# A change to a kernel

A Trainium2 kernel in raw Bass. Each change is traced through the code before it is run; then its result is given, and at the end why.

## The inputs

The reference program's inputs, by name, type and shape:

~~~text
x: float32 [6250, 256]
src: int32 [206250]
dst: int32 [206250]
L0_gnn_W: float32 [256, 256]
L0_gnn_att_src: float32 [4, 64]
L0_gnn_att_dst: float32 [4, 64]
L0_gnn_bias: float32 [256]
L0_ffn_ln_w: float32 [256]
L0_ffn_ln_b: float32 [256]
L0_ffn_W: float32 [256, 256]
L0_ffn_b: float32 [256]
~~~

## The kernel

This version passes the check below. Parts that the changes do not touch are left out, as marked.

~~~python
import itertools
import concourse.bass as bass
from concourse import mybir
from contextlib import ExitStack
F32 = mybir.dt.float32
I32 = mybir.dt.int32
I16 = mybir.dt.int16
U32 = mybir.dt.uint32
U16 = mybir.dt.uint16
BF16 = mybir.dt.bfloat16
ALU = mybir.AluOpType
ACT = mybir.ActivationFunctionType
AX = mybir.AxisListType
N, C, H, HID = 6250, 256, 4, 64
E_IN = 206250
P = 128
NT = -(-N // P)
# ... lines 18 to 43 left out
QT = 7
NQ = NT // QT
assert NQ * QT == NT
# ... lines 47 to 50 left out
ITERS = 30
CH = 2
NC = -(-NT // CH)
SHORT = NT - (NC - 1) * CH
assert CH == 2 and SHORT == 1
FT = [0, 4, 8, 14, 21, 28, 35, 42, NT]
NF = len(FT) - 1
FRONT = 3
JOIN = FT[FRONT] // CH
assert FT[FRONT] == CH * JOIN
OWN_ACT = [2, 2, 3]
assert all(b - a == QT for a, b in zip(FT[FRONT:], FT[FRONT + 1:]))
HS = 100.0
class Plan:
    def __init__(self, fetch, pace, below, share, norm, own, scale, step, mean, root, ready, every):
        n = QT
        self.at = dict(fetch=(fetch, pace, n), below=(below, 1, 1), share=(share, 1, 1), norm=(norm, 1, 1), own=(own, step, n),
                       scale=(scale, step, n), join=(scale + 1, step, n), both=(scale + 2, step, n),
                       spread=(scale + 3, step, n), mean=(mean, 1, 1), root=(root, 1, 1), ready=(ready, every, n))
    def last(self, stage):
        first, every, count = self.at[stage]
        return first + every * (count - 1)
PLANS = {FRONT: Plan(-QT, 1, 3, 9, 7, 13, 9, 3, 32, 37, 39, 1)}
for b in range(FRONT + 1, NF):
    q = 24 + 80 * (b - FRONT - 1)
    PLANS[b] = Plan(q, 8, q + 54, q + 62, q + 63, q + 70, q + 70, 11, q + 141, q + 148, q + 151, 3)
def due(q, stage):
    for b, plan in PLANS.items():
        first, every, count = plan.at[stage]
        i = q.n - first
        if 0 <= i < every * count and i % every == 0:
            return b, i // every
    return None
def ready_at(j):
    t = min(CH * j + CH, NT) - 1
    if t < FT[FRONT - 1]:
        return 0
    if t < FT[FRONT]:
        return THIRD
    b = (t - FT[FRONT]) // QT + FRONT
    first, every, _ = PLANS[b].at["ready"]
    return first + every * (t - FT[b]) + 1
ALL = ITERS * NC
FAR0, EARLY = 42, 48
ROUND, APART, WIDE, THIRD = FT[FRONT - 1] // CH, JOIN, 10, 4
FAVOUR = 8
def passes():
    left, last, made = [ITERS] * NC, [-ALL] * NC, []
    for q in range(ALL):
# ... lines 100 to 104 left out
        last[j] = q
# ... lines 106 to 112 left out
RT, RX, RV, G3 = 3, 5, 15, 3
assert RV % G3 == 0 and FAR0 % G3 == 0 and ALL % G3 == 0
FAR = [q >= FAR0 and q % 3 != 2 and j != NC - 1 for q, j in enumerate(ORDER)]
def tally(marks):
    return list(itertools.accumulate(int(m) for m in marks))
def ring_tally(marks, ring):
    seen, of = [0] * ring, []
    for q, m in enumerate(marks):
        seen[q % ring] += int(m)
        of.append(seen[q % ring])
    return of
NEARS = tally(not f for f in FAR)
FARS = tally(FAR)
SENT = ring_tally(FAR, RT)
TURNED = ring_tally(FAR, RX)
ROOTS = [q + 1 if q < FAR0 else FAR0 + (q - FAR0) // G3 + 1 for q in range(ALL)]
BEHIND = 2
# ... lines 130 to 136 stand in the diff
def stores():
    at, free = {}, 0
    for q, j in sorted((q, j) for j, q in SEEN.items()):
        step = q + BEHIND + 6
        if q < ALL - WIDE:
            step = max(step, free)
            free = step + SPACED
        at[step] = j
    assert len(at) == NC
    return at
STORES = stores()
class At:
    def __init__(self, n):
        self.n = n
        self.runs = 0 <= n < ALL
        if self.runs:
            self.j, self.far = ORDER[n], FAR[n]
            self.w = SHORT if self.j == NC - 1 else CH
            self.u, self.v, self.t, self.x = n % RX, n % RV, n % RT, NEARS[n] % 2
    def late(self, lag):
        return [At(q) for q in range(self.n - 6, self.n + 6) if 0 <= q < ALL and q + lag(q) == self.n]
    def on(self, d):
        return At(self.n + d)
class Chain:
    def __init__(self, eng, sem):
        self.eng, self.sem, self.base, self.n, self.reg = eng, sem, 0, 0, 0
    def add(self, ins):
        self.n += 1
        return ins.then_inc(self.sem, 1)
    def mark(self):
        return self.base + self.n
    def wait(self, mark=None):
        self.eng.wait_ge(self.sem, self.reg + (self.mark() if mark is None else mark))
def turns(eng, count, body, chain=None, written=1):
# ... lines 171 to 173 left out
    if written == count:
# ... lines 175 to 178 left out
    with eng.Fori(written, count) as i:
# ... lines 180 to 182 left out
    if chain:
        assert chain.n == per
        chain.base, chain.n, chain.reg = chain.base + per * (count - written), 0, 0
def back(i, u, lag, ring):
    turns_back = (max(lag - u, 0) + ring - 1) // ring
    if isinstance(i, int) and i < turns_back:
        return None
    return i - turns_back, u - lag + turns_back * ring
def schedule(stages, ring):
    def body(i):
        for u in range(ring):
            for stage, lag in stages:
                at = back(i, u, lag, ring)
                if at:
                    stage(*at)
    return body
def drain(stages, ring, steps):
    for extra in range(max(lag for _, lag in stages)):
        for stage, lag in stages:
            if lag > extra:
                k = steps + extra - lag
                stage(k // ring, k % ring)
def part_tiles(b):
    return b * QT, (b + 1) * QT
def wait_count(eng, sem, count):
    if isinstance(count, int) and count <= 0:
        return
    eng.wait_ge(sem, count)
def node_rows(ap, t0, t1):
    pieces = []
    for p0, p1 in ((0, FULL // 16 * 16), (FULL // 16 * 16, FULL)):
        pieces.append((p0, p1, t0, t1, ap[p0 * NT:p1 * NT, :].rearrange("(p i) c -> p i c", i=NT)[:, t0:t1, :]))
    n = min(max(REST - t0, 0), t1 - t0)
    if n:
        pieces.append((FULL, P, t0, t0 + n, ap[FULL * NT + t0:FULL * NT + t0 + n, :].rearrange("(a i) c -> a i c", a=1)))
    return pieces
def build(nc, x, src, dst, gW, att_src, att_dst, gbias, ln_w, ln_b, fW, fb, out):
# ... lines 220 to 227 left out
    with ExitStack() as ctx:
        sb = lambda name, shape, dt=F32: ctx.enter_context(nc.sbuf_tensor(name, shape, dt))
        sem = lambda name: ctx.enter_context(nc.semaphore(name))
        res = dict(
            ident=sb("ident", [P, P]),
            ones=sb("ones", [P, P]),
            X=sb("X", [P, NT, C]),
            half_neg=sb("half_neg", [P, NT]),
            bst=sb("bst", [P, NT, 6]),
            mv=sb("mv", [P, NT, 2]),
            ve=sb("ve", [P, NT]),
            rstd=sb("rstd", [P, NT]),
            nmr=sb("nmr", [P, NT]),
# ... lines 241 to 246 left out
            WT=sb("WT", [P, 2, C]),
            b100=sb("b100", [P, C]),
# ... lines 249 to 272 left out
def attention(nc, sem, res, dram, x, src, dst, gW, att_src, att_dst, gbias, ln_w, ln_b, fW, fb):
    ident, ones, X, mv, rstd, ve = (res[n] for n in ("ident", "ones", "X", "mv", "rstd", "ve"))
    bst, half_neg, adsum, eself = (res[n] for n in ("bst", "half_neg", "adsum", "eself"))
# ... lines 276 to 281 left out
    with ExitStack() as ctx:
# ... lines 283 to 290 left out
        HROW = 2 * QT * ROW
        assert HROW + RL * SB // 2 <= 2 * T * ROW
        hrow = early[:, 0:HROW].rearrange("p (a t f) -> p a t f", a=2, t=QT)
# ... lines 294 to 308 left out
        first = sb("first", [P, 1])
# ... lines 310 to 325 left out
        assert CW + JB * 512 // 2 + 4 * P + C <= SUMS * T
# ... lines 327 to 329 left out
        gbb = flat1[:, SUMS * T - C:SUMS * T]
        ends = [0, *itertools.accumulate((2 * C, 2 * WID, 2 * WID, 2 * C, 4 * C))]
# ... lines 332 to 335 left out
        lnwb = sb("lnwb", [P, C])
        lnbb = sb("lnbb", [P, C])
        brow = sb("brow", [P, ROW])
        fWs = sb("fWs", [P, 2, C])
        fWr = sb("fWr", [P, 2, C])
# ... lines 341 to 360 left out
        psum = ctx.enter_context(nc.psum_tensor("psum", [P, 8 * 512], F32))
        bank = [psum[:, i * 512:(i + 1) * 512] for i in range(8)]
# ... lines 363 to 365 left out
        ps_fill = [psum[:, n * 2048:n * 2048 + CW] for n in range(2)]
        assert SUMS * T <= 7 * 512
        ps_m, ps_w = psum[:, 0:SUMS * T].rearrange("p (h f t) -> p h f t", h=H, t=T), bank[7][:, 0:H * L]
# ... lines 369 to 437 left out
        def gathered(eng, k):
            for q in range(FLY):
                eng.wait_ge(s_g[q], 16 * (((k + 1) * T - q + FLY - 1) // FLY))
        def sync_prepare(sp):
# ... lines 442 to 447 left out
            for b in range(NQ):
                if b == REST // QT:
                    sp.wait_ge(s_xpad, 1)
                for p0, p1, t0, t1, rows in node_rows(x, *part_tiles(b)):
                    sp.dma_start(X[p0:p1, t0:t1, :], rows).then_inc(s_x[b], 16)
# ... lines 453 to 462 left out
            for b in range(NQ):
                sp.wait_ge(s_hrow, (b + 1) * QT)
                sp.dma_start(haug.rearrange("(p i) c -> p i c", i=NT)[:, b * QT:(b + 1) * QT, :],
# ... lines 466 to 481 left out
        def scalar_prepare(act):
# ... lines 483 to 496 left out
            def copy_x(t):
# ... lines 498 to 500 left out
                nc.scalar.activation(xT[:, t % 2, :, :], ps_xt[t % 2][:, 0:C].rearrange("p (k n) -> p k n", k=2),
                                     ACT.Copy).then_inc(s_xtc, 1)
            def logits(t):
                act.wait_ge(s_h, t + 1)
                act.wait_ge(s_rstd, t + 1)
                nc.scalar.activation(adsum[:, t, :], ps_h[t % HB][:, ROW:WID], ACT.Copy, scale=rstd[:, t:t + 1]).then_inc(s_adsum, 1)
# ... lines 507 to 520 left out
        def scalar_attend(act):
            def resets(k):
                u = k % R
                return nc.scalar.activation(by_head(reset[:, u, 0:H * L])[:, :, 1:L],
                                            ZC[:, k * T:(k + 1) * T].unsqueeze(1).to_broadcast([P, H, T]), ACT.Copy)
            def keeps(k):
                wait_count(act, s_sums, H * (k - 1))
                nc.scalar.activation(keep[:, k % 2, :, 1:T], KEEP[:, k * T + 1:(k + 1) * T].unsqueeze(1).to_broadcast([P, HR, T - 1]),
# ... lines 529 to 562 left out
        def gpsimd_prepare(pool):
# ... lines 564 to 572 left out
            g.memset(X[96:P, REST:NT, :], 0.0).then_inc(s_xpad, 1)
# ... lines 574 to 576 left out
            ch.wait()
            g.memset(nullrow[:, SUMS:ROW], NEG).then_inc(s_pads, 1)
            ch.add(g.memset(half_neg[:, :], -0.5))
# ... lines 580 to 589 left out
            def root(b):
                t0, t1 = b * QT, (b + 1) * QT
                pool.wait_ge(s_stats, b + 1)
                ch.wait()
                g.tensor_tensor(rstd[:, t0:t1], ve[:, t0:t1], half_neg[:, t0:t1], ALU.pow).then_inc(s_rstd, QT)
            for i in range(NS):
                find_row(i)
                if i >= QT + 2 and (i - 2) % QT == 0:
                    root((i - 2) // QT - 1)
# ... lines 599 to 626 left out
        def vector_prepare(dve):
# ... lines 628 to 641 left out
            ch.wait()
# ... lines 643 to 645 left out
            v.tensor_copy(first[:, :], D[:, 0:1])
            ch.add(v.tensor_copy(lasts[:, :], D[:, SB - 1:CW:SB]))
            ch.wait()
            for j in range(4):
                last = v.tensor_scalar(lastd[:, j, :], ident[:, :], lasts[:, j:j + 1], None, ALU.mult)
            last.then_inc(s_lastd, 1)
            v.tensor_copy(D16[:, :], D[:, :]).then_inc(s_d16, 1)
            v.tensor_copy(first_idx[:, :], first[:, :])
            dve.wait_ge(s_in, 16 * 4)
            for k in range(2):
                for a in range(2):
                    last = v.tensor_tensor(wprod[:, k, a, :], W[:, k, :], attb[:, a, :], ALU.mult)
            ch.add(last)
            ch.wait()
            for k in range(2):
                for a in range(2):
                    last = v.tensor_reduce(W2[:, k, SUMS + a * H:SUMS + (a + 1) * H],
                                           wprod[:, k, a, :].rearrange("p (h f) -> p h f", h=H),
                                           axis=AX.X, op=ALU.add)
# ... lines 665 to 670 left out
            ch.wait()
# ... lines 672 to 679 left out
            def stats(t):
                b = t // QT
                if t % QT == 0:
                    dve.wait_ge(s_x[b], 48 if t < REST else 32)
                ins = v.bn_stats(bst[:, t, :], X[:, t, :])
                if t % QT == QT - 1:
                    ch.add(ins)
                    ch.wait()
                    t0, t1 = b * QT, (b + 1) * QT
                    for t in range(t0, t1):
                        last = v.bn_aggr(mv[:, t, :], bst[:, t, :])
                    ch.add(last)
                    ch.wait()
                    v.tensor_scalar(ve[:, t0:t1], mv[:, t0:t1, 1], EPS, None, ALU.add).then_inc(s_stats, 1)
            def rows(t):
                b = t // QT
                dve.wait_ge(s_adsum, t + 1)
                if b >= 2 and t % QT == 0:
                    dve.wait_ge(s_hst[b % 2], 16 * (b // 2))
                v.scalar_tensor_tensor(out=hrow[:, b % 2, t % QT, :], in0=ps_h[t % HB][:, 0:ROW], scalar=rstd[:, t:t + 1],
                                       in1=brow[:, :], op0=ALU.mult, op1=ALU.add).then_inc(s_hrow, 1)
            dve.wait_ge(s_colsum, 1)
            for k in range(2):
                last = v.scalar_tensor_tensor(out=W2c[:, k, :], in0=ps_b[:, 0:WID], scalar=-1.0 / C, in1=W2[:, k, :],
                                              op0=ALU.mult, op1=ALU.add)
            last.then_inc(s_center, 1)
            for t in range(QT):
                stats(t)
            LAG = 40
            for t in range(NT + LAG):
                if t < NS:
                    count_edges(t)
                if t + QT < NT:
                    stats(t + QT)
                if t == NS - 1:
                    dve.wait_ge(s_cnt2, NS)
                    ch.add(v.scalar_tensor_tensor(out=begin[:, :], in0=sign1[:, :], scalar=SB / 2.0, in1=cnt2[:, :],
                                                  op0=ALU.mult, op1=ALU.add))
                    ch.wait()
                    ch.add(v.tensor_scalar(begin[:, :], begin[:, :], SB * (NSB / 2.0), None, ALU.add))
                    ch.wait()
# ... lines 721 to 724 left out
                    ch.wait()
                    ch.add(v.tensor_tensor(where[:, :, :], where[:, :, :], some[:, :].unsqueeze(1).to_broadcast([P, 2, NT]), ALU.mult))
                    ch.wait()
# ... lines 728 to 730 left out
                    ch.wait()
# ... lines 732 to 736 left out
            ch.add(v.tensor_scalar(junk[:, :], D[:, :], first[:, :], 0.0, ALU.is_equal, ALU.add, accum_out=e1[:, :]))
            ch.wait()
            v.tensor_scalar(ZC[:, :], KEEP[:, :], -1.0, -NEG, ALU.add, ALU.mult).then_inc(s_init, 1)
            ch.add(v.scalar_tensor_tensor(out=e1[:, :], in0=part[:, :], scalar=float(CW), in1=e1[:, :],
                                          op0=ALU.mult, op1=ALU.add))
            ch.wait()
            v.tensor_scalar(e1_idx[:, :], e1[:, :], -1.0, None, ALU.add)
            ch.add(v.tensor_scalar(meq[:, :], ps_last[:, 3 * P:4 * P], first[:, :], None, ALU.is_equal))
            ch.wait()
            ch.add(v.tensor_tensor(meq[:, :], meq[:, :], tri[:, :], ALU.mult))
            ch.wait()
            v.tensor_scalar(maskneg[:, :], meq[:, :], -1.0, -NEG, ALU.add, ALU.mult)
            v.scalar_tensor_tensor(out=eself[:, :, :], in0=adsum[:, :, H:2 * H], scalar=SLOPE, in1=adsum[:, :, H:2 * H],
                                   op0=ALU.mult, op1=ALU.max)
            dve.wait_ge(s_wf, 16 * 4)
            for k in range(2):
                v.tensor_tensor(fWr[:, k, :], fWs[:, k, :], lnwb[:, :], ALU.mult)
                last = v.tensor_tensor(wprod[:, k, 0, :], fWs[:, k, :], lnbb[:, :], ALU.mult)
            ch.add(last)
            ch.wait()
            v.tensor_reduce(rowmean[:, :], fWr[:, :, :], axis=AX.X, op=ALU.add)
            ch.add(v.tensor_reduce(bcol[:, :], wprod[:, :, 0, :], axis=AX.X, op=ALU.add))
            ch.wait()
            v.tensor_scalar(rowmean[:, :], rowmean[:, :], 1.0 / C, None, ALU.mult)
            ch.add(v.tensor_tensor(bcol[:, :], bcol[:, :], fbc[:, :], ALU.add))
            ch.wait()
            for k in range(2):
                v.tensor_scalar(fWr[:, k, :], fWr[:, k, :], rowmean[:, k:k + 1], HS, ALU.subtract, ALU.mult)
                last = v.tensor_scalar(bdiag[:, k, :], ident[:, :], bcol[:, k:k + 1], HS, ALU.mult, ALU.mult)
            last.then_inc(s_center, 1)
            dve.wait_ge(s_wt, 1)
            for a in range(2):
                v.tensor_copy(WT[:, a, :], ps_xt[a][:, 0:C])
            ch.add(v.tensor_copy(b100[:, :], ps_b[:, 0:C]))
# ... lines 771 to 773 left out
            for h in range(H):
                dve.wait_ge(s_head, h + 1)
                v.tensor_tensor_scan(AD[:, h, :], KEEP[:, :], ps_fill[h % 2], 0.0, ALU.mult, ALU.add).then_inc(s_fill, 1)
        def vector_attend(dve):
# ... lines 778 to 780 left out
            def logit_sum(k):
# ... lines 782 to 787 left out
                done["z"] = ch.mark()
            def logit_leaky(k):
                u = k % R
                ch.wait(done["z"])
                ch.add(v.scalar_tensor_tensor(out=by_head(lz[:, u, :])[:, :, 1:L], in0=z[:, k % 2, :, :], scalar=SLOPE,
                                              in1=z[:, k % 2, :, :], op0=ALU.mult, op1=ALU.max))
                done["lz"] = ch.mark()
            def max_forward(k):
                u = k % R
                ch.wait(done["lz"])
# ... lines 798 to 800 left out
                done["fw"] = ch.mark()
            def max_backward(k):
                u = k % R
                ch.wait(done["fw"])
# ... lines 805 to 807 left out
                done["bm"] = ch.mark()
            def below_max(k):
                u = k % R
                ch.wait(max(done["bm"], done["msg"]))
                v.tensor_tensor(el[:, k % 2, :], lz[:, u, :], bm[:, u, :], ALU.subtract).then_inc(s_el, 1)
                v.tensor_copy(by_head(lz[:, (u + 1) % R, :])[:, :, 0:1], by_head(bm[:, u, :])[:, :, T:L])
            def messages(k):
                u = k % R
                dve.wait_ge(s_w, k + 1)
                for h in range(H):
                    wait_count(dve, s_sums, H * (k - 1) + h + 1)
                    w = by_head(ps_w)[:, h, 1:L].unsqueeze(2).to_broadcast([P, T, HR])
                    last = v.tensor_tensor(ps_m[:, h, :, :].rearrange("p f t -> p t f"), G[:, u, :, h * HR:(h + 1) * HR], w, ALU.mult)
                ch.add(last)
                done["msg"] = ch.mark()
            def carry_in(k):
                ch.wait(done["msg"])
                dve.wait_ge(s_sums, H * k)
                for h in range(H):
                    first = ps_m[:, h, :, 0:1]
                    last = v.scalar_tensor_tensor(out=first, in0=RS[:, (k - 1) % 2, h, :, T - 1:T], scalar=decay[:, k % R, h:h + 1],
                                                  in1=first, op0=ALU.mult, op1=ALU.add)
                ch.add(last)
                done["msg"] = ch.mark()
            def sums_of(k, h):
                if h == 0:
                    ch.wait(done["msg"])
                    wait_count(dve, s_rows, k - 1)
                v.tensor_tensor_scan(RS[:, k % 2, h, :, :].rearrange("p f t -> p (f t)"), keep[:, k % 2, :, :].rearrange("p f t -> p (f t)"),
                                     ps_m[:, h, :, :].rearrange("p f t -> p (f t)"), 0.0, ALU.mult, ALU.add).then_inc(s_sums, 1)
# ... lines 838 to 851 left out
        def tensor_prepare(pe):
# ... lines 853 to 860 left out
            def transposes(t):
                if t % QT == 0:
                    pe.wait_ge(s_x[t // QT], 48 if t < REST else 32)
                if t >= 2:
                    pe.wait_ge(s_xtc, t - 1)
                for k in range(2):
                    last = nc.tensor.transpose(ps_xt[t % 2][:, k * P:(k + 1) * P], X[:, t, k * P:(k + 1) * P], ident[:, :])
# ... lines 868 to 918 left out
        def vector_fix(dve):
# ... lines 920 to 923 left out
            for h in range(H):
                last = v.tensor_scalar(tdiag[:, h, :], ident[:, :], tail[:, SUMS + h:SUMS + h + 1], None, ALU.mult)
            last.then_inc(s_tdiag, 1)
            dve.wait_ge(s_trow, 1)
            ch.add(v.tensor_tensor(tm, ps_trow.rearrange("p (h q) -> p h q", h=H),
                                   maskneg[:, :].unsqueeze(1).to_broadcast([P, H, P]), ALU.add))
            ch.wait()
            v.tensor_reduce(tmax, tm, axis=AX.X, op=ALU.max).then_inc(s_tmax, 1)
            dve.wait_ge(s_tmax, 1)
            v.tensor_tensor(tm, tm, tmax.unsqueeze(2).to_broadcast([P, H, P]), ALU.subtract).then_inc(s_tlog, 1)
            dve.wait_ge(s_e1, 16)
            ch.add(v.tensor_tensor(emax, tmax, last_row[:, SUMS:ROW], ALU.max))
            ch.wait()
# ... lines 937 to 940 left out
            v.tensor_tensor(heads(fixed), heads(last_row), escale[:, 0, :].unsqueeze(2).to_broadcast([P, H, HR]), ALU.mult)
            dve.wait_ge(s_tsum, 1)
            ch.add(v.tensor_tensor(heads(earlier), heads(ps_tsum), escale[:, 1, :].unsqueeze(2).to_broadcast([P, H, HR]), ALU.mult))
            ch.wait()
# ... lines 945 to 971 left out
def scan_ffn(nc, sem, res, dram, out, s_merged):
    ident, mv, rstd, nmr, ve, bst, half_neg = (res[n] for n in ("ident", "mv", "rstd", "nmr", "ve", "bst", "half_neg"))
    X, WT, b100, eself, end_idx = (res[n] for n in ("X", "WT", "b100", "eself", "end_idx"))
    haug, sums = dram["haug"], dram["sums"]
    with ExitStack() as ctx:
        sb = lambda name, shape, dt=F32: ctx.enter_context(nc.sbuf_tensor(name, shape, dt))
        Hs = sb("Hs", [P, NT, C])
        own = sb("own", [P, 2, QT, ROW])
        S = sb("S", [P, 2, QT, ROW])
        th, h1, hs = (sb(n, [P, RT, CH * C]) for n in ("th", "h1", "hs"))
        h2, h2T = (sb(n, [P, RX, CH * C]) for n in ("h2", "h2T"))
        turned = nc.dram_tensor("turned", (RX, P, 2 * CH * C), U16).ap()
        apart = sb("apart", [P, 2, 2, QT, H])
        share = sb("share", [P, 2, 2, QT, H])
        spare = sb("spare", [P, 1])
        den = sb("den", [P, 2, QT, H])
        part = sb("partw", [P, 2, 2, QT, H])
        cst = sb("cst", [P, RV, CH, 9])
        cmv = sb("cmv", [P, RV, CH, 2])
        rs = sb("rs", [P, RV, CH])
        nmean = sb("nmean", [P, NT])
        psum = ctx.enter_context(nc.psum_tensor("ps", [P, 8 * 512], F32))
        assert FT[1] * C == 2 * 512 == (FT[2] - FT[1]) * C and (FT[3] - FT[2]) * C == 3 * 512
        ps_sum = [psum[:, n * 512:m * 512] for n, m in ((4, 6), (6, 8), (0, 3))]
        ps_g = [psum[:, n * 512:(n + 1) * 512] for n in (3, 7, 0, 1, 2)]
        ps_x = [psum[:, n * 512:(n + 1) * 512] for n in (4, 5)]
        ps_m = psum[:, 6 * 512:6 * 512 + C]
        ps_part = psum[:, 6 * 512 + C:6 * 512 + C + 2 * QT * H].rearrange("p (b i h) -> p b i h", b=2, h=H)
        s_own = [sem(f"s_own{b}") for b in range(NF)]
        s_S = [sem(f"s_S{q}") for q in range(FLY)]
        s_below = sem("s_below")
        s_share = sem("s_share")
        s_part = sem("s_part")
        s_ownw = sem("s_ownw")
        s_ownt = sem("s_ownt")
        s_weighted = sem("s_weighted")
        s_joined = sem("s_joined")
        s_taken = sem("s_taken")
        s_scaled = sem("s_scaled")
        s_agg = sem("s_agg")
        s_added = sem("s_added")
# ... lines 1013 to 1021 stand in the diff
        s_xp = sem("s_xp")
        s_h2T = sem("s_h2T")
        s_prod = sem("s_prod")
        s_dffn = sem("s_dffn")
        s_bn = sem("s_bn")
        s_pffn = sem("s_pffn")
        s_split = sem("s_split")
        s_sent = [sem(f"s_sent{n}") for n in range(RT)]
        s_turned = [sem(f"s_turned{n}") for n in range(RX)]
# ... lines 1031 to 1036 stand in the diff
            for q in range(ALL + after):
                step(At(q))
        def pieces(b):
            n = FT[b + 1] - FT[b]
            if b == FRONT - 1:
                return [(0, QT - n // 2, 0, n // 2), (1, QT - n // 2, n // 2, n)]
            if b == FRONT:
                return [(0, 0, 0, FT[1]), (1, 0, FT[1], n)]
            return [(b % 2, 0, 0, n)]
        def tiles_before(b):
            return QT * (b - FRONT)
        def sync(sp):
            def own_rows(b):
                t0, t1 = FT[b:b + 2]
                sp.dma_start(own[:, b % 2, 0:t1 - t0, :], haug.rearrange("(p i) c -> p i c", i=NT)[:, t0:t1, :]).then_inc(s_own[b], 16)
            def send(q):
# ... lines 1053 to 1061 left out
            def store(j):
                sp.wait_ge(s_fin, FINISHED[j])
                for p0, p1, t0, t1, rows in node_rows(out, j * CH, min((j + 1) * CH, NT)):
                    sp.dma_start(rows, X[p0:p1, t0:t1, :]).then_inc(s_out, 16)
                    parts[0] += 1
            sp.wait_ge(s_merged, 16)
            for b in range(FRONT + 2):
# ... lines 1069 to 1073 left out
            def own_row(b, i):
                t = FT[b] + i
# ... lines 1076 to 1078 left out
            for b in range(FRONT + 2, NF):
                first, every, count = PLANS[b - 2].at["join"]
                for i in range(count):
                    loads[first + every * i + 4] = b, i
            def step(p):
                if p.runs and p.far:
                    send(p)
                q = p.on(-1)
                if q.runs and q.far:
# ... lines 1088 to 1094 left out
        def gpsimd(pool):
# ... lines 1096 to 1098 left out
            def end_row(b, i):
                t = FT[b] + i
                wait_count(pool, s_S[t % FLY], 16 * (t // FLY))
                if b == FRONT and i in (0, FT[1]):
                    pool.wait_ge(s_scaled, 1 if i == 0 else 2)
                if b == FRONT + 1 and i == 0:
                    pool.wait_ge(s_scaled, FRONT)
                if b == FRONT + 1 and i < FT[1]:
                    pool.wait_ge(s_weighted, i + 1)
                if i == 0 and b >= FRONT + 2:
                    pool.wait_ge(s_weighted, tiles_before(b - 1))
                n, slot, first, _ = next(piece for piece in pieces(b) if piece[2] <= i < piece[3])
                pool.indirect_dma_start(out=S[:, n, slot + i - first, :], out_offset=None, in_=sums[:, :],
                                        in_offset=bass.IndirectOffsetOnAxis(ap=end_idx[:, t:t + 1], axis=0),
                                        ).then_inc(s_S[t % FLY], 16)
            def roots(b):
                t0, t1 = FT[b:b + 2]
                pool.wait_ge(s_x1var, b + 1)
                ch.add(g.tensor_tensor(rstd[:, t0:t1], ve[:, t0:t1], half_neg[:, t0:t1], ALU.pow))
                ch.wait()
                g.tensor_tensor(nmr[:, t0:t1], rstd[:, t0:t1], nmean[:, t0:t1], ALU.mult).then_inc(s_x1root, 1)
            def own_tile(b, i):
                if i == 0:
                    pool.wait_ge(s_own[b], 16 if b < FRONT + 2 else 16 * QT)
                    pool.wait_ge(s_part, b + 1)
                o = own[:, b % 2, i, 0:SUMS].rearrange("p (h f) -> p h f", h=H)[:, :, 0:HID]
                g.tensor_tensor(o, o, part[:, b % 2, 1, i, :].unsqueeze(2).to_broadcast([P, H, HID]), ALU.mult).then_inc(s_ownt, 1)
            def add(q):
                pool.wait_ge(s_tanh, q.n + 1)
                wait_count(pool, s_silu, q.n + 1 - RT)
                pool.nop(nofuse=True)
                n = q.w * C
                g.tensor_tensor(h1[:, q.t, 0:n], chunk_rows(Hs, q.j, q.w), th[:, q.t, 0:n], ALU.add).then_inc(s_add, 1)
            def root(q, count):
                last = q.n + count - 1
                pool.wait_ge(s_ve, last + 1)
                wait_count(pool, s_aff, last + 1 - RV)
                of = slice(q.v, q.v + count)
                g.tensor_tensor(rs[:, of, :], cmv[:, of, :, 1], half_neg[:, 0:count * CH].rearrange("p (a c) -> p a c", c=CH),
                                ALU.pow).then_inc(s_r, 1)
            for b in range(FRONT):
                for i in range(FT[b + 1] - FT[b]):
                    end_row(b, i)
            roots(0)
            end_row(FRONT, 0)
            end_row(FRONT, 1)
            add(At(0))
            add(At(1))
            end_row(FRONT, 2)
            end_row(FRONT, 3)
            roots(1)
            root(At(0), 1)
            root(At(1), 1)
            add(At(2))
            add(At(3))
            roots(2)
            end_row(FRONT, 4)
            end_row(FRONT, 5)
            end_row(FRONT, 6)
            root(At(2), 1)
            root(At(3), 1)
            add(At(4))
            def step(p):
                if p.n < 5:
                    return
                if due(p, "fetch"):
# ... lines 1165 to 1171 stand in the diff
                for q in p.late(ROOTING):
                    if 4 <= q.n < FAR0:
                        root(q, 1)
                    if q.n >= FAR0 and q.n % G3 == G3 - 1:
                        root(q.on(1 - G3), G3)
            iterate(step, 4)
        def scalar(act):
            def shares(b):
                act.wait_ge(s_below, b + 1)
                n = FT[b + 1] - FT[b]
                nc.scalar.activation(share[:, b % 2, :, 0:n, :], apart[:, b % 2, :, 0:n, :], ACT.Tanh, scale=0.5).then_inc(s_share, 1)
            def own_tile(b, i):
                if i == 0:
                    act.wait_ge(s_own[b], 16)
                    act.wait_ge(s_part, b + 1)
# ... lines 1187 to 1189 left out
                return last
            def normalise(b, i):
                t = FT[b] + i
                if i == 0:
                    act.wait_ge(s_x1root, b + 1)
                last = nc.scalar.activation(Hs[:, t, :], X[:, t, :], ACT.Identity,
                                            scale=rstd[:, t:t + 1], bias=nmr[:, t:t + 1])
                if t % CH or t == NT - 1:
                    last.then_inc(s_norm, 1)
            def front_own(b):
                for i in range(OWN_ACT[b]):
                    last = own_tile(b, i)
                last.then_inc(s_ownw, 1)
            def front_rows(b, chunk):
                for i in range(CH * chunk, CH * (chunk + 1)):
# ... lines 1205 to 1211 stand in the diff
                    if FAR[before]:
                        act.wait_ge(s_split, FARS[before])
                    else:
                        act.wait_ge(s_xp, NEARS[before])
                nc.scalar.activation(h2[:, q.u, 0:n], h1[:, q.t, 0:n], ACT.Silu, scale=1.0 / HS).then_inc(s_silu, 1)
            def copy_t(q):
                n = q.w * C
                act.wait_ge(s_xp, NEARS[q.n])
                wait_count(act, s_prod, q.n + 1 - RX)
                nc.scalar.activation(h2T[:, q.u, 0:n], ps_x[q.x][:, 0:n], ACT.Copy).then_inc(s_h2T, 1)
            def split(q):
                act.wait_ge(s_silu, q.n + 1)
                wait_count(act, s_sent[q.t], 16 * (SENT[q.n] - 1))
                nc.scalar.activation(hs[:, q.t, :].bitcast(U16).rearrange("p (l c) -> p l c", l=2),
                                     h2[:, q.u, :].bitcast(U16).rearrange("p (c l) -> p l c", l=2), ACT.Copy).then_inc(s_split, 1)
# ... lines 1227 to 1236 stand in the diff
            nc.scalar.activation(spare[:, :], half_neg[:, 0:1], ACT.Silu)
            shares(0)
            front_own(0)
            shares(1)
            front_own(1)
            front_rows(0, 0)
            tanh(At(0))
            shares(2)
            front_rows(0, 1)
            tanh(At(1))
            front_own(2)
            silu(At(0))
            silu(At(1))
            copy_t(At(0))
            copy_t(At(1))
            front_rows(1, 0)
            tanh(At(2))
            front_rows(1, 1)
            tanh(At(3))
            silu(At(2))
            silu(At(3))
            copy_t(At(2))
            copy_t(At(3))
            front_rows(2, 0)
            tanh(At(4))
            def step(p):
                if p.n <= 4:
                    return
                if due(p, "share"):
# ... lines 1266 to 1273 stand in the diff
                    if q.far:
                        split(q)
                for q in p.late(SILU):
                    if q.n >= 4:
                        silu(q)
                for q in p.late(COPYING):
                    if q.n >= 4 and not q.far:
                        copy_t(q)
            iterate(step, 4)
        def vector(dve):
            dve.wait_ge(s_merged, 16)
            ch = Chain(dve, s_dffn)
            v = nc.vector
            ch.add(v.memset(cst[:, :, :, 6:8], 0.0))
            ch.add(v.memset(cst[:, :, :, 8:9], C * EPS))
            ch.wait()
            def shares(b):
                t0, t1 = FT[b:b + 2]
                i, n = b % 2, t1 - t0
                for q in range(FLY):
                    dve.wait_ge(s_S[q], 16 * ((t1 - q + FLY - 1) // FLY))
                for m, slot, i0, i1 in pieces(b):
                    gathered, alone = S[:, m, slot:slot + i1 - i0, SUMS:ROW], eself[:, t0 + i0:t0 + i1, :]
# ... lines 1297 to 1299 left out
            def norms(b):
                i, n = b % 2, FT[b + 1] - FT[b]
# ... lines 1302 to 1304 left out
                ch.wait()
                for m, slot, i0, i1 in pieces(b):
                    ch.add(v.tensor_tensor(den[:, i, i0:i1, :], S[:, m, slot:slot + i1 - i0, HID:SUMS:HR], share[:, i, 0, i0:i1, :], ALU.mult))
                ch.wait()
                ch.add(v.tensor_tensor(d, d, share[:, i, 1, 0:n, :], ALU.add))
                ch.wait()
                ch.add(v.reciprocal(d, d))
                ch.wait()
                if b >= FRONT:
                    v.tensor_tensor(ps_part[:, i, :, :], share[:, i, 0, :, :], d, ALU.mult)
                    v.tensor_tensor(part[:, i, 1, :, :], share[:, i, 1, :, :], d, ALU.mult).then_inc(s_part, 1)
                    return
                v.tensor_tensor(part[:, i, :, 0:n, :], share[:, i, :, 0:n, :], d.unsqueeze(1).to_broadcast([P, 2, n, H]),
                                ALU.mult).then_inc(s_part, 1)
            def tile_heads(ap, width):
                return ap[:, :, 0:H * width].rearrange("p t (h f) -> p t h f", h=H)[:, :, :, 0:HID]
            def weighted(to, rows, b, a, i0, i1):
                return v.tensor_tensor(tile_heads(to, HID if a == 0 else HR), tile_heads(rows, HR),
                                       part[:, b % 2, a, i0:i1, :].unsqueeze(3).to_broadcast([P, i1 - i0, H, HID]), ALU.mult)
            def gathered(b):
                for m, slot, i0, i1 in pieces(b):
                    last = weighted(Hs[:, FT[b] + i0:FT[b] + i1, :], S[:, m, slot:slot + i1 - i0, :], b, 0, i0, i1)
                return last
            def gathered_tile(b, i):
                n, slot, first, _ = next(piece for piece in pieces(b) if piece[2] <= i < piece[3])
                return v.tensor_tensor(ps_m.rearrange("p (h f) -> p h f", h=H), S[:, n, slot + i - first, 0:SUMS].rearrange("p (h f) -> p h f", h=H)[:, :, 0:HID],
                                       ps_part[:, b % 2, i, :].unsqueeze(2).to_broadcast([P, H, HID]), ALU.mult)
# ... lines 1332 to 1337 left out
            def added(b, i0, i1, agg):
                xs = X[:, FT[b] + i0:FT[b] + i1, :].rearrange("p t c -> p (t c)")
                return v.scalar_tensor_tensor(out=xs, in0=agg, scalar=0.0, in1=xs, op0=ALU.max, op1=ALU.add)
            def tile_joined(b, i):
                for h in range(H):
                    c = slice(h * HR, h * HR + HID)
                    last = v.scalar_tensor_tensor(out=Hs[:, FT[b] + i, h * HID:(h + 1) * HID], in0=S[:, b % 2, i, c],
                                                  scalar=part[:, b % 2, 0, i, h:h + 1], in1=own[:, b % 2, i, c],
                                                  op0=ALU.mult, op1=ALU.add)
                return last
            def spread(b, i):
                return v.bn_stats(bst[:, FT[b] + i, :], X[:, FT[b] + i, :])
            def means(b):
                t0, t1 = FT[b:b + 2]
                for t in range(t0, t1):
                    last = v.bn_aggr(mv[:, t, :], bst[:, t, :])
                ch.add(last)
                ch.wait()
                v.tensor_scalar(nmean[:, t0:t1], mv[:, t0:t1, 0], -1.0, None, ALU.mult)
                v.tensor_scalar(ve[:, t0:t1], mv[:, t0:t1, 1], EPS, 1.0 / (HS * HS), ALU.add, ALU.mult).then_inc(s_x1var, 1)
            def all_joined(b):
                n = FT[b + 1] - FT[b]
# ... lines 1360 to 1362 left out
                ch.wait()
# ... lines 1364 to 1369 left out
            def all_added(b):
                n = FT[b + 1] - FT[b]
                if b == 0:
                    dve.wait_ge(s_scaled, 1)
                    agg = Hs[:, FT[b]:FT[b + 1], :].rearrange("p t c -> p (t c)")
# ... lines 1375 to 1382 left out
                ch.wait()
                means(b)
            def all_weighted(b):
                n = FT[b + 1] - FT[b]
# ... lines 1387 to 1390 left out
            at = {}
            def later_part(q):
                if due(q, "below"):
                    shares(due(q, "below")[0])
                if due(q, "norm"):
                    norms(due(q, "norm")[0])
                if due(q, "scale"):
                    b, i = due(q, "scale")
# ... lines 1399 to 1401 left out
                if due(q, "join"):
                    b, i = due(q, "join")
# ... lines 1404 to 1407 left out
                if due(q, "both"):
                    b, i = due(q, "both")
# ... lines 1410 to 1412 left out
                if due(q, "spread"):
                    b, i = due(q, "spread")
                    dve.wait_ge(s_taken, tiles_before(b) + i + 1)
                    ch.add(spread(b, i))
                    at[b, "spread"] = ch.mark()
                if due(q, "mean"):
                    b = due(q, "mean")[0]
                    ch.wait(at[b, "spread"])
                    means(b)
            def stats(q):
                dve.wait_ge(s_silu, q.n + 1)
                wait_count(dve, s_ve, q.n + 1 - RV)
                for a in range(q.w):
                    last = v.bn_stats(cst[:, q.v, a, 0:6], h2[:, q.u, a * C:(a + 1) * C])
                last.then_inc(s_bn, 1)
            def moments(q):
                dve.wait_ge(s_bn, q.n + 1)
                if q.n >= RV:
                    dve.wait_ge(s_r, ROOTS[q.n - RV])
                dve.nop(nofuse=True)
                for a in range(q.w):
                    last = v.bn_aggr(cmv[:, q.v, a, :], cst[:, q.v, a, :])
                last.then_inc(s_ve, 1)
            def affine(q, a):
                if a == 0:
                    dve.wait_ge(s_prod, q.n + 1)
                    dve.wait_ge(s_r, ROOTS[q.n])
                if a >= q.w:
                    return
                ins = v.scalar_tensor_tensor(out=Hs[:, q.j * CH + a, :], in0=ps_g[q.u][:, a * C:(a + 1) * C],
# ... lines 1443 to 1448 stand in the diff
                v.scalar_tensor_tensor(out=chunk_rows(X, j, w), in0=chunk_rows(Hs, j, w), scalar=1.0 / HS,
                                       in1=chunk_rows(X, j, w), op0=ALU.mult, op1=ALU.add).then_inc(s_fin, 1)
            def spread_of(q):
                stats(q)
                moments(q)
            shares(0)
            norms(0)
            all_joined(0)
            shares(1)
            all_added(0)
            norms(1)
            all_weighted(1)
            shares(2)
            norms(2)
            all_weighted(2)
            all_added(1)
            spread_of(At(0))
            spread_of(At(1))
            all_added(2)
# ... lines 1468 to 1473 stand in the diff
                for q in leads:
                    stats(q)
                for q in lags:
                    affine(q, 0)
                for q in leads:
# ... lines 1479 to 1484 stand in the diff
        def tensor(pe):
            def heads(ap, width):
                return ap[:, 0:H * width].rearrange("p (h f) -> p h f", h=H)[:, :, 0:HID]
            def add_own(b):
                pe.wait_ge(s_scaled, b + 1)
                pe.wait_ge(s_ownw, b + 1)
                for j in range(FT[b + 1] - FT[b]):
                    to = heads(ps_sum[b][:, j * C:(j + 1) * C], HID)
                    nc.tensor.matmul(to, ident[:, :], heads(Hs[:, FT[b] + j, :], HID), start=True, stop=False)
                    last = nc.tensor.matmul(to, ident[:, :], heads(own[:, b % 2, j, :], HR), start=False, stop=True)
                last.then_inc(s_agg, 1)
            def transposes(q):
                pe.wait_ge(s_silu, q.n + 1)
                wait_count(pe, s_h2T, NEARS[q.n] - 2)
                for n in range(q.w * 2):
                    last = nc.tensor.transpose(ps_x[q.x][:, n * P:(n + 1) * P], h2[:, q.u, n * P:(n + 1) * P], ident[:, :])
                last.then_inc(s_xp, 1)
            def product(q):
# ... lines 1503 to 1509 left out
                for a in range(q.w):
                    for k in range(2):
                        last = nc.tensor.matmul(ps_g[q.u][:, a * C:(a + 1) * C], h2T[:, q.u, (a * 2 + k) * P:(a * 2 + k + 1) * P],
# ... lines 1513 to 1524 left out
            def step(p):
                if 3 < p.n < ALL and not p.far:
                    transposes(p)
                if 3 + 2 < p.n < FAR0 + 2:
                    product(p.on(-2))
                for q in p.late(PRODUCT):
# ... lines 1531 to 1534 left out
def kernel(x, src, dst, L0_gnn_W, L0_gnn_att_src, L0_gnn_att_dst, L0_gnn_bias,
# ... lines 1536 to 1548 left out
    out = nc.dram_tensor("out", (N, C), F32, kind="ExternalOutput").ap()
    build(nc, *args, out)
    return run_bass_kernel_spmd(nc, [arrays], core_ids=[0]).results[0]["out"]
~~~

## The check

Each version is built for the chip and then run in the instruction-level simulator with its race detector on. The run must end, and the outputs must be finite and agree with the reference within bounds. A version can fail by a data race, a semaphore race, a deadlock, NaN or inf, wrong values, a read of memory that it has not written, or a refusal by the build. The simulator fills memory that was never written with NaN and refuses most reads of bytes that still belong to an earlier tile.

## Change 1, to the kernel above

~~~diff
--- before.py
+++ after.py
@@ -130,7 +130,11 @@
 def lag(*lags):
     return lambda n: lags[n >= LONG]
 LONG = FAR0 + 9
+VECADD = lag(-6, -6)
 SILU, SPLIT, COPYING, PRODUCT, ROOTING, LEAD, AFFINE = lag(1, 2), lag(2, 3), lag(3, 4), lag(4, 4), lag(3, 3), lag(-3, -3), lag(2, 2)
+BUSY = [q > 90 and any(first <= q < first + every * count and (q - first) % every == 0 for first, every, count in (plan.at["fetch"] for plan in PLANS.values())) for q in range(ALL)]
+BYPOOL = tally(not busy for busy in BUSY)
+BYVEC = tally(BUSY)
 DONE = {q + BEHIND + 2: j for j, q in SEEN.items()}
 FINISHED = {DONE[d]: n + 1 for n, d in enumerate(sorted(DONE))}
 SPACED = 3
@@ -1013,9 +1017,11 @@
         s_x1var = sem("s_x1var")
         s_x1root = sem("s_x1root")
         s_norm = sem("s_norm")
+        s_ready = sem("s_ready")
         s_aff = sem("s_aff")
         s_tanh = sem("s_tanh")
         s_add = sem("s_add")
+        s_vadd = sem("s_vadd")
         s_silu = sem("s_silu")
         s_ve = sem("s_ve")
         s_r = sem("s_r")
@@ -1031,6 +1037,12 @@
         s_fin = sem("s_fin")
         s_out = sem("s_out")
         FIRST, MID, LAST = 0, 1, 2
+        def wait_added(eng, n):
+            if n >= 0:
+                if BUSY[n]:
+                    eng.wait_ge(s_vadd, BYVEC[n])
+                else:
+                    eng.wait_ge(s_add, BYPOOL[n])
         def chunk_rows(ap, j, w):
             return ap[:, j * CH:j * CH + w, :].rearrange("p a c -> p (a c)")
         def iterate(step, after):
@@ -1165,7 +1177,7 @@
                     end_row(*due(p, "fetch"))
                 if due(p, "root"):
                     roots(due(p, "root")[0])
-                if p.runs:
+                if p.runs and not BUSY[p.n]:
                     add(p)
                 if due(p, "own"):
                     own_tile(*due(p, "own"))
@@ -1205,7 +1217,7 @@
                     normalise(b, i)
             def silu(q):
                 n = q.w * C
-                act.wait_ge(s_add, q.n + 1)
+                wait_added(act, q.n)
                 wait_count(act, s_ve, q.n + 1 - RX)
                 if q.n >= RX:
                     before = q.n - RX
@@ -1227,10 +1239,13 @@
             def tanh(q):
                 n = q.w * C
                 if FORMER[q.n] is None:
-                    act.wait_ge(s_norm, q.j + 1)
+                    if q.j < JOIN:
+                        act.wait_ge(s_norm, q.j + 1)
+                    else:
+                        act.wait_ge(s_ready, q.j - JOIN + 1)
                 else:
                     act.wait_ge(s_aff, FORMER[q.n] + 1)
-                wait_count(act, s_add, q.n + 1 - RT)
+                wait_added(act, q.n - RT)
                 act.nop(nofuse=True)
                 nc.scalar.activation(th[:, q.t, 0:n], chunk_rows(Hs, q.j, q.w), ACT.Tanh, scale=1.0 / HS).then_inc(s_tanh, 1)
             act.wait_ge(s_merged, 16)
@@ -1266,8 +1281,6 @@
                     shares(due(p, "share")[0])
                 if THIRD <= p.n < THIRD + JOIN - ROUND:
                     front_rows(FRONT - 1, p.n - THIRD)
-                if due(p, "ready"):
-                    normalise(*due(p, "ready"))
                 if p.runs:
                     tanh(p)
                 for q in p.late(SPLIT):
@@ -1443,6 +1456,19 @@
                                              scalar=rs[:, q.v, a:a + 1], in1=b100[:, :], op0=ALU.mult, op1=ALU.add)
                 if a == q.w - 1:
                     ins.then_inc(s_aff, 1)
+            def normalise(b, i):
+                t = FT[b] + i
+                if i == 0:
+                    dve.wait_ge(s_x1root, b + 1)
+                last = v.tensor_scalar(Hs[:, t, :], X[:, t, :], rstd[:, t:t + 1], nmr[:, t:t + 1], ALU.mult, ALU.add)
+                if t % CH or t == NT - 1:
+                    last.then_inc(s_ready, 1)
+            def add(q):
+                dve.wait_ge(s_tanh, q.n + 1)
+                wait_count(dve, s_silu, q.n + 1 - RT)
+                dve.nop(nofuse=True)
+                n = q.w * C
+                v.tensor_tensor(h1[:, q.t, 0:n], chunk_rows(Hs, q.j, q.w), th[:, q.t, 0:n], ALU.add).then_inc(s_vadd, 1)
             def final(j):
                 w = SHORT if j == NC - 1 else CH
                 dve.wait_ge(s_aff, SEEN[j] + 1)
@@ -1468,6 +1494,8 @@
             spread_of(At(2))
             spread_of(At(3))
             def step(p):
+                if due(p.on(6), "ready"):
+                    normalise(*due(p.on(6), "ready"))
                 later_part(p)
                 leads = [q for q in p.late(LEAD) if q.n >= 4]
                 lags = [p] if p.n < FAR0 else [q for q in p.late(AFFINE) if q.n >= FAR0]
@@ -1479,6 +1507,9 @@
                     moments(q)
                 for q in lags:
                     affine(q, 1)
+                for q in p.late(VECADD):
+                    if BUSY[q.n]:
+                        add(q)
                 if p.n in DONE:
                     final(DONE[p.n])
             iterate(step, BEHIND + 2)
~~~

### Trace

1. The hunks, in order.
 - Schedule constants: adds `VECADD = lag(-6, -6)`, `BUSY`, `BYPOOL`, `BYVEC`.
 - Semaphores: adds `s_ready` and `s_vadd`.
 - Helper: `wait_added(eng, n)` picks `s_vadd` or `s_add` from `BUSY[n]`.
 - Pool `step`: `add(p)` is skipped where `BUSY[p.n]`.
 - Scalar `silu`: its `s_add` wait becomes `wait_added(act, q.n)`.
 - Scalar `tanh`: the first visit of a chunk waits on `s_norm` or `s_ready`, and the ring wait becomes `wait_added(act, q.n - RT)`.
 - Scalar `step`: the `due(p, "ready")` normalise is removed.
 - Vector: new `normalise` (reads X, rstd, nmr, writes Hs, increments `s_ready`) and `add` (reads Hs, th, writes h1, increments `s_vadd`).
 - Vector `step`: normalise is placed at `due(p.on(6), "ready")`, and `add` in `for q in p.late(VECADD)` under `BUSY`.

2. The extent of `BUSY`. NT = 49 and CH = 2, so NC = 25 and ALL = 30 * 25 = 750. The "fetch" entries are (first, every, count).
 - b = 3 starts at -7 with pace 1.
 - b = 4 starts at 24 with pace 8: 24, 32, ..., 72, all excluded by `q > 90`.
 - b = 5 starts at 104: 104, 112, ..., 152.
 - b = 6 starts at 184: 184, ..., 232.
 - b = 7 starts at 264: 264, ..., 312.

 That makes 21 busy steps. BYVEC[104] = 1, BYVEC[112] = 2, BYVEC[312] = 21. BYPOOL[103] = 104, BYPOOL[105] = 105. The counts agree with `tally`, a running sum that includes the index itself.

3. Pool's side. Pool emits add(0) to add(4) before `step`, then one add for each non-busy n from 5. At n = 103 `s_add` reaches 104, and at n = 105 it reaches 105 = BYPOOL[105]. The pool numbering is consistent.

4. First trips of the moved normalise. PLANS[3] has ready at 39, pace 1, so Vector runs it at p.n = 33 to 39. For i = 0 it waits `s_x1root` >= 4. Pool issues roots(3) at its step 37, before its own add(37), so it must first pass add(36), which needs tanh(36). Could that circle back to Vector, now stopped at the top of step 33? Vector has issued `affine` for n up to 32 (`lags = [p]` below FAR0), so `s_aff` can reach 33. It has also issued moments up to 35 through LEAD -3. Pool's root at step 36 is for n = 33 and needs `s_ve` >= 34, which is available. The `s_x1var` that roots(3) needs comes from means(3) at Vector step 32, already issued. tanh(36) needs `s_aff` >= FORMER[36] + 1, which is met if FORMER[36] <= 32. FORMER and the body of `passes` are left out; `APART` = JOIN = 7 suggests a distance of at least 7, but the use of that constant is not printed. No cycle shows in the printed lines.

5. A later group, b = 4: mean at 24 + 141 = 165, root at 172, ready at 175, so Vector normalises at 169. Pool at 172 has needed tanh(171), while Vector has issued `affine` up to 168 - 2 = 166. A distance of 5 suffices. The margin matches that of step 4 in kind.

6. `s_ready` counts. For b >= 3 the tiles are 14 to 48. Increments come on odd t and on t = 48: tiles 15, 17, ..., 47 give 17, and 48 gives one more, 18 in all. Chunks 7 to 24 need `q.j - JOIN + 1` = 1 to 18. Chunk 10 (tiles 20, 21) crosses b = 3 and b = 4, and its increment comes on tile 21, after tile 20 in Vector's order. For j < 7, `front_rows` on Scalar still raises `s_norm` to 7. Those counts close.

7. Operands of the new normalise. `v.tensor_scalar(Hs..., X..., rstd[:, t:t+1], nmr[:, t:t+1], mult, add)` takes two fp32 [P, 1] pointer scalars of equal dtype, as the Trainium skill's Vector scalar-operand section requires, all in SBUF. rstd and nmr are written by Pool; rstd is ordered by `ch.wait()` ahead of the nmr instruction that increments `s_x1root`. X of those tiles was final before `means`, which precedes the root. Scalar's tanh and Pool's add read Hs after `s_ready` and `s_tanh`. No unordered pair is found here.

8. Does Vector ever emit `add`? The loop is `for q in p.late(VECADD): if BUSY[q.n]: add(q)`. The method is
 `return [At(q) for q in range(self.n - 6, self.n + 6) if 0 <= q < ALL and q + lag(q) == self.n]`.
 With lag(q) = -6 on both sides of LONG, the condition is q - 6 == n, so q = n + 6. The range runs from n - 6 to n + 5, because its stop is exclusive. For n = 98, the q wanted is 104 and the range is 92 to 103: 104 is absent. For n = 106, wanted 112, range 100 to 111: absent. For n = 306, wanted 312, range 300 to 311: absent. The list is empty at every step.

 For contrast, LEAD = -3 wants n + 3, inside the range, and the largest positive lag, 4, wants n - 4, also inside. Only -6 falls on the open end.

9. Could another place emit the vector add? The only printed `.then_inc(s_vadd, 1)` is in Vector's `add`, and its only printed call is that loop. The semaphore is new in this change, so the left-out lines, untouched by it, cannot increment it. `s_vadd` remains 0.

10. Following the waits. silu(104): SILU is lag(1, 2) with LONG = 51, so it falls at Scalar step 106, and `wait_added(act, 104)` becomes `eng.wait_ge(s_vadd, 1)`. Scalar may reach an earlier stop: step 106 begins with tanh(106), whose ring wait is for 103, not busy, so `s_add` >= 104 is met. Next, the silu of 104 stops for ever. `s_silu` stays at 104. Pool's add(107) needs `s_tanh` >= 108 and never gets it. Vector's stats(104) needs `s_silu` >= 105 and stops at step 101. Tensor and the stores follow. Nothing else frees Scalar.

11. Faults that might precede step 106. h1 is still written only by Pool, and th and h1 reuse is guarded by the same silu and add counts. The semaphores each have one incrementing engine. Up to 103, `wait_added` reduces to the former `s_add` counts. Nothing found earlier is certain.

12. Weighing. The empty `late(VECADD)` list leaves 21 additions unissued and `s_vadd` at zero, while Scalar waits for it to be 1. This holds on every schedule, and the wait comes before any wrong value in h1 could be read. The dependence of step 4 on the unseen FORMER, if it failed, would also be a hang. The forecast is that the run will stop with engines waiting for ever.

Verdict before the run: it deadlocks (chance of passing: 2 in 100).

### Result

The version deadlocked.

~~~text
DeadlockException: Deadlock detected!
simulate(): machine quiescent with 5 timeline(s) still parked — deadlock:
  Core 0: ACT is stuck at I-18009 (EventSemaphore, just before kernel.py:1228): s_vadd (Sem233) is 0 and must be >= 1. Nothing found on this core adds to it.
  Core 0: PL is stuck at I-11241 (EventSemaphore, just before kernel.py:1143): s_tanh (Sem231) is 107 and must be >= 108. ACT I-18014 (Activation, kernel.py:1250) would add 1, but comes 3 instructions after I-18009, where ACT is stuck; 642 more instructions would add to it.
  Core 0: PE is stuck at I-41972 (EventSemaphore, just before kernel.py:1531): s_silu (Sem234) is 104 and must be >= 105. ACT I-18010 (Activation, kernel.py:1228) would add 1, but comes 1 instruction after I-18009, where ACT is stuck; 645 more instructions would add to it.
  Core 0: DVE is stuck at I-31878 (EventSemaphore, just before kernel.py:1439): s_silu (Sem234) is 104 and must be >= 105. ACT I-18010 (Activation, kernel.py:1228) would add 1, but comes 1 instruction after I-18009, where ACT is stuck; 645 more instructions would add to it.
  Core 0: SP is stuck at I-837 (EventSemaphore, just before kernel.py:1067): s_split (Sem243) is 42 and must be >= 43. ACT I-18025 (Activation, kernel.py:1237) would add 1, but comes 9 instructions after I-18009, where ACT is stuck; 409 more instructions would add to it.
~~~

## Trying a fix

Step 8, with steps 9 and 10, found it: `late` never returns `n + 6`, so ACT waits for `s_vadd` >= 1 while it is 0. The other four waits follow. A lag of -5 falls inside the range; the other printed lags already do.

~~~diff
--- before.py
+++ after.py
@@ -131,5 +131,5 @@
     return lambda n: lags[n >= LONG]
 LONG = FAR0 + 9
-VECADD = lag(-6, -6)
+VECADD = lag(-5, -5)
 SILU, SPLIT, COPYING, PRODUCT, ROOTING, LEAD, AFFINE = lag(1, 2), lag(2, 3), lag(3, 4), lag(4, 4), lag(3, 3), lag(-3, -3), lag(2, 2)
 BUSY = [q > 90 and any(first <= q < first + every * count and (q - first) % every == 0 for first, every, count in (plan.at["fetch"] for plan in PLANS.values())) for q in range(ALL)]
~~~

Vector now issues add(104) at step 99, and all 21 additions are emitted. In that step stats(102) already waits for silu(102), which Scalar issues after tanh(104), so the new `s_tanh` wait adds no cycle; its `s_silu` wait is for silu(101). Counts reach 21. The remaining risk is a race or an order in left-out lines around the moved `normalise`, which the deadlock at step 106 could have hidden for later groups. Chance of passing: 88 in 100.

The patched version passed the check.

The pass confirms that the 21 Vector additions, the moved `normalise` and both counters hold together in the simulator; the patched version was not run on a chip. The patch cures the fault and adds no order beyond the change's own. It gives up one step of lead for the additions. `late` could still be mended, since another lag of -6 would again return an empty list without an error.

## Why change 1 failed

Two rules in the code decide the case: Python's `range` leaves out its stop, and a wait for a count of at least 1 cannot pass on a semaphore that no issued instruction increments. Before the change, Pool called `add(p)` directly, outside `late`, and the lags in use all lay inside the range. A chip would hang as well (not run): the Trainium skill's page on debugging hangs lists unsatisfiable semaphore waits as a usual cause.

The trace in hindsight. The forecast before the failing run was right. Step 8 decided it by running the range at n = 98, 106 and 306; steps 9 and 10 followed it to the stopped wait. The deciding steps 8, 9 and 10 hold.

Steps 4 and 5 rested on the left-out FORMER. The failing run got past step 4's place at 33 to 39. It never reached step 5's place at 169, but the patched version ran through it and passed, so neither place stops the run.

To carry over. When work is placed through a lag-filtered search, test the new lag against both ends of the search range at one concrete step, and confirm that the semaphore's increments are emitted as often as the waits count on, here 21 times.
